# A change to a kernel

A Trainium2 kernel in Tile for eight cores. Each change is traced through the code before it is run; then its result is given, and at the end why.

## The inputs

From the reference program:

~~~python
kernel_name = 'mk_adj_ffn_d2_adj_r2_089a06'
~~~

The reference program's inputs, by name, type and shape, before any split over the cores:

~~~text
x: bfloat16 [128, 128, 128]
adj: bfloat16 [128, 128]
L0_gnn_W: bfloat16 [128, 128]
L0_gnn_a: bfloat16 [256, 1]
L0_ffn_gate_w: bfloat16 [128, 16]
L0_ffn_gate_b: bfloat16 [16]
L0_ffn_w1: bfloat16 [16, 128, 256]
L0_ffn_w2: bfloat16 [16, 128, 256]
L0_ffn_w3: bfloat16 [16, 256, 128]
L1_gnn_w1_loop: bfloat16 [128, 128]
L1_gnn_w1_neigh: bfloat16 [128, 128]
L1_gnn_b1: bfloat16 [128]
L1_gnn_w2_loop: bfloat16 [128, 128]
L1_gnn_w2_neigh: bfloat16 [128, 128]
L1_gnn_b2: bfloat16 [128]
L1_ffn_weight: bfloat16 [1, 8, 128, 128]
L1_ffn_proj_w: bfloat16 [8, 128]
L1_ffn_proj_b: bfloat16 [8]
L1_ffn_scale: bfloat16 [1, 1, 128]
~~~

## The kernel

This version passes the check below.

~~~python
import concourse.bass as bass
import concourse.tile as tile
from concourse import mybir
F32 = mybir.dt.float32
F16 = mybir.dt.float16
BF = mybir.dt.bfloat16
I32 = mybir.dt.int32
U32 = mybir.dt.uint32
ALU = mybir.AluOpType
ACT = mybir.ActivationFunctionType
AX = mybir.AxisListType
PE = mybir.EngineType.PE
NB = 16
NG = 4
CW = 32
NT1 = 80
MT = 48
def input_shard_spec():
    return {"x": (("core_a", "core_b", "hbm"), None, None)}
def kernel(tc, ins, outs):
    nc = tc.nc
    out = outs[0]
    V, S, P, G, SY = nc.vector, nc.scalar, nc.tensor, nc.gpsimd, nc.sync
    xs_d = nc.dram_tensor("xsort", [NT1 * 128, 128], BF)
    ys_d = nc.dram_tensor("ysort", [NT1 * 128, 128], BF)
    x3_d = nc.dram_tensor("x3d", [2048, 128], F32)
    ps_d = nc.dram_tensor("posd", [2048], I32)
    mx_d = nc.dram_tensor("mx", [MT * 128, 128], F16)
    my_d = nc.dram_tensor("my", [MT * 128, 128], BF)
    with tc.sbuf_pool(name="const", bufs=1) as cp, \
            tc.sbuf_pool(name="big", bufs=1) as bp, \
            tc.sbuf_pool(name="work", bufs=2) as wp, \
            tc.psum_pool(name="pa", bufs=2) as pa, \
            tc.psum_pool(name="pb", bufs=2) as pb_, \
            tc.psum_pool(name="pc", bufs=2) as pc_, \
            tc.psum_pool(name="ta", bufs=1) as ta, \
            tc.psum_pool(name="tb", bufs=1) as tb, \
            tc.sbuf_pool(name="lp", bufs=1) as lp:
        def ps(shape, dt=F32, st=0):
            return (pa, pb_, pc_)[st].tile(shape, dt, name=f"ps{st}", tag=f"ps{st}")
        def pst(shape, dt=F16, st=0):
            if st == 2:
                return ps(shape, dt, 2)
            return (ta, tb)[st].tile(shape, dt, name=f"pt{st}", tag=f"pt{st}")
        def wt(shape, dt, name, st, bufs=1):
            return wp.tile(shape, dt, name=f"{name}{st}", tag=f"{name}{st}", bufs=bufs)
        ident16 = cp.tile([128, 128], F16, name="ident16")
        identb = cp.tile([128, 128], BF, name="identb")
        ident32 = cp.tile([128, 128], F32, name="ident32")
        ones_b = cp.tile([128, 128], BF, name="ones_b")
        tri = cp.tile([128, 128], BF, name="tri")
        G.memset(ident32[:], 0.0)
        G.affine_select(out=ident32[:], in_=ident32[:], compare_op=ALU.not_equal, fill=1.0, base=0,
                        pattern=[[-1, 128]], channel_multiplier=1)
        V.tensor_copy(ident16[:], ident32[:])
        V.tensor_copy(identb[:], ident32[:])
        G.memset(ones_b[:], 1.0)
        G.affine_select(out=tri[:], in_=ones_b[:], compare_op=ALU.is_gt, fill=0.0, base=0,
                        pattern=[[1, 128]], channel_multiplier=-1)
        ecol = cp.tile([128, 8, 16], F32, name="ecol")
        G.iota(ecol[:], pattern=[[0, 8], [1, 16]], base=0, channel_multiplier=0, allow_small_or_imprecise_dtypes=True)
        tie = cp.tile([128, 8, 16], F32, name="tie")
        V.tensor_scalar(tie[:], ecol[:], -(2.0 ** -22), None, ALU.mult)
        ones16 = cp.tile([128, 256], F32, name="ones16")
        G.memset(ones16[:], 1.0)
        iota = cp.tile([128, 256], BF, name="iota")
        G.iota(iota[:], pattern=[[1, 256]], base=0, channel_multiplier=0, allow_small_or_imprecise_dtypes=True)
        jidx = cp.tile([128, 1], F32, name="jidx")
        G.iota(jidx[:], pattern=[[1, 1]], base=0, channel_multiplier=1, allow_small_or_imprecise_dtypes=True)
        onesrow = cp.tile([1, 128], BF, name="onesrow")
        G.memset(onesrow[:], 1.0)
        xin = bp.tile([128, NB, 128], BF, name="xin")
        for g in range(NG):
            (SY if g % 2 == 0 else S).dma_start(xin[:, 4 * g:4 * g + 4, :], ins["x"][4 * g:4 * g + 4, :, :].rearrange("b n d -> n b d"))
        adj = cp.tile([128, 128], BF, name="adj")
        SY.dma_start(adj[:], ins["adj"][:, :])
        W0 = cp.tile([128, 128], BF, name="W0")
        S.dma_start(W0[:], ins["L0_gnn_W"][:, :])
        avec = cp.tile([128, 2], BF, name="avec")
        S.dma_start(avec[:], ins["L0_gnn_a"][:, :].rearrange("(k p) o -> p (k o)", k=2))
        stab = bp.tile([128, 256, 128], BF, name="stab")
        gw = cp.tile([128, 16], BF, name="gw")
        SY.dma_start(gw[:], ins["L0_ffn_gate_w"][:, :])
        gb = cp.tile([1, 16], BF, name="gb")
        SY.dma_start(gb[:], ins["L0_ffn_gate_b"][:].unsqueeze(0))
        g1l = cp.tile([128, 128], BF, name="g1l")
        g1n = cp.tile([128, 128], BF, name="g1n")
        g2w = cp.tile([128, 256], BF, name="g2w")
        g2h = cp.tile([128, 256], BF, name="g2h")
        b1 = cp.tile([128, 1], BF, name="b1")
        b1f = cp.tile([128, 1], F32, name="b1f")
        b2 = cp.tile([1, 128], BF, name="b2")
        b2h = cp.tile([1, 128], BF, name="b2h")
        SY.dma_start(g1l[:], ins["L1_gnn_w1_loop"][:, :])
        SY.dma_start(g1n[:], ins["L1_gnn_w1_neigh"][:, :])
        SY.dma_start(g2w[:, 0:128], ins["L1_gnn_w2_loop"][:, :])
        SY.dma_start(g2w[:, 128:256], ins["L1_gnn_w2_neigh"][:, :])
        SY.dma_start(b1[:], ins["L1_gnn_b1"][:].unsqueeze(1))
        SY.dma_start(b2[:], ins["L1_gnn_b2"][:].unsqueeze(0))
        V.tensor_copy(b1f[:], b1[:])
        V.tensor_scalar(g2h[:], g2w[:], 0.5, None, ALU.mult)
        V.tensor_scalar(b2h[:], b2[:], 0.5, None, ALU.mult)
        cbi = cp.tile([8, 256], I32, name="cbi")
        G.iota(cbi[:], pattern=[[1, 256]], base=0, channel_multiplier=0)
        prt = cp.tile([8, 1], I32, name="prt")
        G.iota(prt[:], pattern=[[1, 1]], base=0, channel_multiplier=1)
        V.tensor_tensor(cbi[:], cbi[:], prt[:, 0:1].broadcast_to([8, 256]), ALU.arith_shift_right)
        V.tensor_scalar(cbi[:], cbi[:], 1, None, ALU.bitwise_and)
        bits = cp.tile([8, 256], BF, name="bits")
        V.tensor_copy(bits[:], cbi[:])
        pw = cp.tile([8, 128], BF, name="pw")
        SY.dma_start(pw[:], ins["L1_ffn_proj_w"][:, :])
        pb = cp.tile([1, 8], BF, name="pb")
        SY.dma_start(pb[:], ins["L1_ffn_proj_b"][:].unsqueeze(0))
        scal = cp.tile([1, 128], BF, name="scal")
        SY.dma_start(scal[:], ins["L1_ffn_scale"][0])
        _p1p = tc.sbuf_pool(name="p1p", bufs=1, reuse_waits="tile")
        p1p = _p1p.__enter__()
        wall = p1p.tile([128, 16, 768], BF, name="wall")
        SY.dma_start(wall[:, :, 0:256], ins["L0_ffn_w1"][:].rearrange("e d h -> d e h"))
        SY.dma_start(wall[:, :, 256:512], ins["L0_ffn_w2"][:].rearrange("e d h -> d e h"))
        for k in range(2):
            SY.dma_start(wall[:, :, 512 + 128 * k:640 + 128 * k], ins["L0_ffn_w3"][:, k * 128:(k + 1) * 128, :].rearrange("e p o -> p e o"))
        wf = wall[:].rearrange("p e f -> p (e f)")
        zero = cp.tile([128, 1024], BF, name="zero")
        V.memset(zero[:], 0.0)
        for z in range(6):
            SY.dma_start(mx_d[:, :].rearrange("(p a) f -> p (a f)", p=128)[:, z * 1024:(z + 1) * 1024], zero[:].bitcast(F16))
        t = pst([128, 128], BF)
        P.transpose(t[:, 0:8], pw[:], identb[0:8, 0:8])
        pwT = cp.tile([128, 8], BF, name="pwT")
        V.tensor_copy(pwT[:], t[:, 0:8])
        t = pst([128, 128], BF)
        P.transpose(t[:], adj[:], identb[:])
        adjT = cp.tile([128, 128], BF, name="adjT")
        V.tensor_copy(adjT[:], t[:])
        mneg = cp.tile([128, 4, 128], BF, name="mneg")
        for k in range(4):
            V.tensor_scalar(mneg[:, k, :], adj[:], 0.0, -1e30, ALU.is_equal, ALU.mult)
        t = pst([128, 128], BF)
        P.transpose(t[:], W0[:], identb[:])
        WT = cp.tile([128, 128], BF, name="WT")
        V.tensor_copy(WT[:], t[:])
        q = ps([128, 2])
        P.matmul(q[:], lhsT=WT[:], rhs=avec[:], start=True, stop=True)
        wa = cp.tile([128, 2], F32, name="wa")
        V.tensor_copy(wa[:], q[:])
        wa1 = cp.tile([128, 1], F16, name="wa1")
        V.tensor_copy(wa1[:], wa[:, 0:1])
        wa2r = cp.tile([128, 128], F16, name="wa2r")
        V.tensor_scalar(wa2r[:], ones_b[:], wa[:, 1:2], None, ALU.mult)
        q = ps([128, 128])
        P.matmul(q[:], lhsT=onesrow[:], rhs=scal[:], start=True, stop=True)
        scb = cp.tile([128, 128], F32, name="scb")
        V.tensor_copy(scb[:], q[:])
        x1 = bp.tile([128, NB, 128], F32, name="x1")
        def rsqrt(dst, var, n, st):
            ve = wt([128, n], F32, "ve", st)
            V.tensor_scalar(ve[:], var, 1e-5, None, ALU.add)
            sh = wt([128, n], I32, "sh", st)
            V.tensor_scalar(sh[:], ve[:].bitcast(I32), 1, None, ALU.arith_shift_right)
            yi = wt([128, n], I32, "yi", st)
            V.tensor_scalar(yi[:], sh[:], -1.0, float(0x5f3759df), ALU.mult, ALU.add)
            y = yi[:].bitcast(F32)
            for it in range(2):
                a = wt([128, n], F32, "na", st)
                V.tensor_tensor(a[:], y, y, ALU.mult)
                V.scalar_tensor_tensor(a[:], a[:], -0.5, ve[:], ALU.mult, ALU.mult)
                o = dst if it == 1 else wt([128, n], F32, "ny", st)
                V.scalar_tensor_tensor(o[:], a[:], 1.5, y, ALU.add, ALU.mult)
                y = o[:]
        def layernorm(src, dst, mv, st):
            rstd = wt([128, 4], F32, "rstd", st)
            nmr = wt([128, 4], F32, "nmr", st)
            for k in range(4):
                st6 = wt([128, 6], F32, "st6", st, 4)
                V.bn_stats(st6[:], src[:, k, :])
                V.bn_aggr(mv[:, k, :], st6[:])
            rsqrt(rstd, mv[:, :, 1], 4, st)
            V.scalar_tensor_tensor(nmr[:], mv[:, :, 0], -1.0, rstd[:], ALU.mult, ALU.mult)
            for k in range(4):
                if k % 2 == 0:
                    V.tensor_scalar(dst[:, k, :], src[:, k, :], mv[:, k, 0:1], rstd[:, k:k + 1], ALU.subtract, ALU.mult)
                else:
                    S.activation(dst[:, k, :], src[:, k, :], ACT.Identity, bias=nmr[:, k:k + 1], scale=rstd[:, k:k + 1])
            return nmr
        def transp(src, dst, dt, idt, st):
            t = pst([128, 4, 128], dt, st)
            for k in range(4):
                P.transpose(t[:, k, :], src[:, k, :], idt[:])
            S.copy(dst[:], t[:])
        def signs(lo, hi):
            for o in range(lo, hi):
                if o % 16 == 0:
                    fw = lp.tile([8, 128, 32], BF, name="fw", bufs=2, offset=0)
                    SY.dma_start(fw[:], ins["L1_ffn_weight"][0][:, :, 2 * o:2 * o + 32])
                q = ps([128, 2, 256], st=2)
                for k in range(2):
                    P.matmul(q[:, k, :], lhsT=fw[:, :, 2 * (o % 16) + k], rhs=bits[:], start=True, stop=True)
                S.activation(stab[:, :, 2 * o:2 * o + 2].rearrange("p c k -> p k c"), q[:], ACT.Sign)
        def gat(g):
            sl = slice(4 * g, 4 * g + 4)
            st = g % 2
            xn = wt([128, 4, 128], F16, "xn", st)
            mv = wt([128, 4, 2], F32, "mv", st)
            layernorm(xin[:, sl, :], xn, mv, st)
            xnT = wt([128, 4, 128], F16, "xnT", st)
            transp(xn, xnT, F16, ident16, st)
            wh = lp.tile([128, 4, 128], F16, name="wh", bufs=2, offset=16384)
            pw_ = ps([128, 4, 128], st=st)
            for k in range(4):
                P.matmul(pw_[:, k, :], lhsT=xnT[:, k, :], rhs=W0[:], start=True, stop=True)
            S.copy(wh[:], pw_[:])
            p1 = ps([128, 4], st=st)
            for k in range(4):
                P.matmul(p1[:, k:k + 1], lhsT=xnT[:, k, :], rhs=wa1[:], start=True, stop=True)
            pe = ps([128, 4, 128], st=st)
            P.matmul(pe[:].rearrange("p a b -> p (a b)"), lhsT=wa2r[:], rhs=xnT[:].rearrange("p a b -> p (a b)"), start=True, stop=False)
            P.matmul(pe[:].rearrange("p a b -> p (a b)"), lhsT=identb[:], rhs=mneg[:].rearrange("p a b -> p (a b)"), start=False, stop=True)
            s1 = wt([128, 4], F32, "s1", st)
            V.tensor_copy(s1[:], p1[:])
            m2 = wt([128, 4], F32, "m2", st)
            V.tensor_reduce(m2[:], pe[:], axis=AX.X, op=ALU.max)
            zm = wt([128, 4], F32, "zm", st)
            V.tensor_tensor(zm[:], s1[:], m2[:], ALU.add)
            nm = wt([128, 4], F32, "nm", st)
            V.scalar_tensor_tensor(nm[:], zm[:], 0.2, zm[:], ALU.mult, ALU.max)
            V.tensor_scalar(nm[:], nm[:], -1.0, None, ALU.mult)
            c1 = wt([128, 4], F32, "c1", st)
            V.tensor_tensor(c1[:], s1[:], nm[:], ALU.add)
            c2 = wt([128, 4], F32, "c2", st)
            V.scalar_tensor_tensor(c2[:], s1[:], 0.2, nm[:], ALU.mult, ALU.add)
            e1 = lp.tile([128, 4, 128], F16, name="e1", bufs=2, offset=18432)
            e2 = lp.tile([128, 4, 128], F16, name="e2", bufs=2, offset=20480)
            p = lp.tile([128, 4, 128], F16, name="p", bufs=2, offset=22528)
            for k in range(4):
                S.activation(e1[:, k, :], pe[:, k, :], ACT.Exp, bias=c1[:, k:k + 1], scale=1.0)
                S.activation(e2[:, k, :], pe[:, k, :], ACT.Exp, bias=c2[:, k:k + 1], scale=0.2)
            V.tensor_tensor(p[:], e1[:], e2[:], ALU.max)
            pT = lp.tile([128, 4, 128], F16, name="pT", bufs=2, offset=24576)
            transp(p, pT, F16, ident16, st)
            ri = wt([128, 4], F32, "ri", st)
            prs = ps([128, 4], st=st)
            for k in range(4):
                P.matmul(prs[:, k:k + 1], lhsT=pT[:, k, :], rhs=ones_b[:, 0:1], start=True, stop=True)
            V.reciprocal(ri[:], prs[:])
            po = ps([128, 4, 128], st=st)
            for k in range(4):
                P.matmul(po[:, k, :], lhsT=pT[:, k, :], rhs=wh[:, k, :], start=True, stop=True)
            for k in range(4):
                res = V.scalar_tensor_tensor(x1[:, 4 * g + k, :], po[:, k, :], ri[:, k:k + 1], xin[:, 4 * g + k, :], ALU.mult, ALU.add)
            return res
        def fill(last):
            for z in range(10):
                f = SY.dma_start(xs_d[:, :].rearrange("(p a) f -> p (a f)", p=128)[:, z * 1024:(z + 1) * 1024], zero[:])
                tc.add_manual_dep(f.ins, last.ins.name, mybir.DependencyInfo(mybir.DependencyClass.Sync, mybir.DependencyReason.DATA),
                                  reason="not in the way of the first loads")
        def extra(dst, cnt, sh, shape, nm):
            i = wt(shape, I32, nm + "i", 2)
            V.tensor_scalar(i[:], cnt, 1.0, 1.0, ALU.max, ALU.subtract)
            j = wt(shape, I32, nm + "j", 2)
            V.tensor_scalar(j[:], i[:], sh, None, ALU.logical_shift_right)
            V.tensor_copy(dst[:], j[:])
        def bc3(ap):
            return ap.unsqueeze(2).broadcast_to([128, 8, 16])
        pos = [bp.tile([128, 2, 8], U32, name=f"pos{h}") for h in range(2)]
        pr = [bp.tile([128, 2, 8], F32, name=f"pr{h}") for h in range(2)]
        sc = []
        n0 = bp.tile([128, 16], F32, name="n0")
        nb0 = bp.tile([128, 16], F32, name="nb0")
        de0 = bp.tile([128, 16], F32, name="de0")
        inc = bp.tile([128, 2, 16], F32, name="inc")
        def route(h):
            xns = p1p.tile([128, 8, 128], F16, name="xns", tag="xns", bufs=2)
            pl = ps([128, 8, 16], st=2)
            for g in range(2):
                t0 = 8 * h + 4 * g
                mv = wt([128, 4, 2], F32, "mv", 2)
                xn = xns[:, 4 * g:4 * g + 4, :]
                layernorm(x1[:, t0:t0 + 4, :], xn, mv, 2)
                xnT = wt([128, 4, 128], F16, "xnT", 2)
                transp(xn, xnT, F16, ident16, 2)
                for k in range(4):
                    P.matmul(pl[:, 4 * g + k, :], lhsT=xnT[:, k, :], rhs=gw[:], start=True, stop=False)
                    P.matmul(pl[:, 4 * g + k, :], lhsT=onesrow[:], rhs=gb[:], start=False, stop=True)
            lg = p1p.tile([128, 8, 16], F32, name="lg", bufs=2)
            V.tensor_tensor(lg[:], pl[:], tie[:], ALU.add)
            mx = p1p.tile([128, 8, 8], F32, name="mx", bufs=2)
            for k in range(8):
                V.max(mx[:, k, :], lg[:, k, :])
            selm = p1p.tile([128, 8, 16], BF, name="selm", bufs=2)
            V.tensor_tensor(selm[:], lg[:], bc3(mx[:, :, 1]), ALU.is_ge)
            oh1 = p1p.tile([128, 8, 16], F32, name="oh1", bufs=2)
            V.tensor_tensor(oh1[:], lg[:], bc3(mx[:, :, 0]), ALU.is_ge)
            oh2 = p1p.tile([128, 8, 16], F32, name="oh2", bufs=2)
            V.tensor_tensor(oh2[:], selm[:], oh1[:], ALU.subtract)
            dv = wt([128, 8], F32, "dv", 2)
            V.tensor_tensor(dv[:], mx[:, :, 0], mx[:, :, 1], ALU.subtract)
            th = wt([128, 8], F32, "th", 2)
            S.activation(th[:], dv[:], ACT.Tanh, scale=0.5)
            V.tensor_scalar(pr[h][:, 0, :], th[:], 0.5, 0.5, ALU.mult, ALU.add)
            V.tensor_scalar(pr[h][:, 1, :], th[:], -0.5, 0.5, ALU.mult, ALU.add)
            rk = ps([128, 9, 16], st=2)
            for b in range(9):
                for b2 in range(b):
                    P.matmul(rk[:, b, :], lhsT=ones_b[:], rhs=selm[:, b2, :], start=(b2 == 0), stop=(b == 8 and b2 == 7))
                if b < 8:
                    P.matmul(rk[:, b, :], lhsT=tri[:], rhs=selm[:, b, :], start=(b == 0), stop=True)
            de = wt([128, 16], F32, "mde", 2)
            ge = p1p.tile([128, 8, 16], F32, name="mge", bufs=2)
            if h == 0:
                V.tensor_copy(n0[:], rk[:, 8, :])
                rkt = rk
                extra(nb0, n0[:], 7, [128, 16], "mx")
                V.tensor_tensor_scan(inc[:, 0, :], ones16[:, 0:16], nb0[:], 0.0, ALU.mult, ALU.add)
                V.tensor_tensor(de[:], inc[:, 0, :], nb0[:], ALU.subtract)
                V.tensor_tensor(de[:], de[:], ecol[:, 0, :], ALU.subtract)
                V.tensor_scalar(de0[:], de[:], 128.0, float(15 * 128), ALU.mult, ALU.add)
                V.scalar_tensor_tensor(ge[:], rkt[:, 0:8, :], 128.0, de0[:].unsqueeze(1).broadcast_to([128, 8, 16]), ALU.is_ge, ALU.mult)
            else:
                rkt = wp.tile([128, 9, 16], F32, name="rkt", bufs=1)
                V.tensor_tensor(rkt[:], rk[:], n0[:].unsqueeze(1).broadcast_to([128, 9, 16]), ALU.add)
                dl = wt([128, 16], F32, "mdl", 2)
                extra(dl, rkt[:, 8, :], 7, [128, 16], "mx")
                V.tensor_tensor(dl[:], dl[:], nb0[:], ALU.subtract)
                V.tensor_tensor_scan(inc[:, 1, :], ones16[:, 0:16], dl[:], inc[:, 0, 15:16], ALU.mult, ALU.add)
                V.tensor_tensor(de[:], inc[:, 1, :], dl[:], ALU.subtract)
                V.tensor_tensor(de[:], de[:], nb0[:], ALU.subtract)
                V.tensor_tensor(de[:], de[:], ecol[:, 0, :], ALU.subtract)
                V.tensor_scalar(de[:], de[:], 128.0, float(15 * 128), ALU.mult, ALU.add)
                V.tensor_tensor(de[:], de[:], de0[:], ALU.subtract)
                thr = wt([128, 16], F32, "thr", 2)
                V.tensor_scalar(thr[:], nb0[:], 128.0, 128.0, ALU.mult, ALU.add)
                g2 = wp.tile([128, 8, 16], F32, name="g2", bufs=1)
                V.tensor_tensor(g2[:], rkt[:, 0:8, :], thr[:].unsqueeze(1).broadcast_to([128, 8, 16]), ALU.is_ge)
                V.tensor_tensor(g2[:], g2[:], de[:].unsqueeze(1).broadcast_to([128, 8, 16]), ALU.mult)
                V.scalar_tensor_tensor(ge[:], rkt[:, 0:8, :], 128.0, de0[:].unsqueeze(1).broadcast_to([128, 8, 16]), ALU.is_ge, ALU.mult)
                V.tensor_tensor(ge[:], ge[:], g2[:], ALU.add)
            V.scalar_tensor_tensor(ge[:], ecol[:], 128.0, ge[:], ALU.mult, ALU.add)
            V.tensor_tensor(ge[:], rkt[:, 0:8, :], ge[:], ALU.add)
            for k, o in ((0, oh1), (1, oh2)):
                V.tensor_tensor(o[:], o[:], ge[:], ALU.mult)
                pf = wt([128, 8], F32, "pf", 2)
                V.tensor_reduce(pf[:], o[:], axis=AX.X, op=ALU.add)
                si = wt([128, 8], I32, "si", 2)
                V.tensor_scalar(si[:], pf[:], float(MT * 128 - 1), None, ALU.min)
                sj = wt([128, 8], I32, "sj", 2)
                V.tensor_scalar(sj[:], si[:], 127, None, ALU.bitwise_and)
                V.tensor_scalar(si[:], si[:], 7, None, ALU.logical_shift_right)
                V.scalar_tensor_tensor(pos[h][:, k, :], sj[:], float(MT), si[:], ALU.mult, ALU.add)
            for b in range(8):
                for k in range(2):
                    i = G.indirect_dma_start(out=mx_d[:, :], out_offset=bass.IndirectOffsetOnAxis(ap=pos[h][:, k, b:b + 1], axis=0),
                                             in_=xns[:, b, :], in_offset=None)
                    for j in sc:
                        tc.declare_no_dep(i.ins, j.ins, reason="distinct rows")
                    sc.append(i)
        def experts():
            bcx = wp.tile([32, 1], F32, name="bcx", bufs=1)
            ge0 = wp.tile([32, 1], F32, name="ge0", bufs=1)
            jk = p1p.tile([32, 32], F32, name="jkx", bufs=1)
            V.tensor_scalar(jk[:], inc[0:32, :, :].rearrange("p a b -> p (a b)"), jidx[0:32, 0:1], 0.0, ALU.is_le, ALU.add, accum_out=bcx[:])
            V.tensor_scalar(ge0[:], inc[0:32, 0, 15:16], jidx[0:32, 0:1], -16.0, ALU.is_le, ALU.mult)
            V.tensor_tensor(bcx[:], bcx[:], ge0[:], ALU.add)
            V.tensor_scalar(bcx[:], bcx[:], 15.0, 768.0, ALU.min, ALU.mult)
            qb = ps([1, 32], st=2)
            P.transpose(qb[:], bcx[:], ident32[0:32, 0:32])
            tab = bp.tile([1, 32], I32, name="tab")
            V.tensor_copy(tab[:], qb[:])
            NT = 47
            mxv = mx_d[:, :].rearrange("(p t) f -> p t f", t=MT)
            myv = my_d[:, :].rearrange("(p t) f -> p t f", t=MT)
            vals = []
            for c in range(8):
                n = min(4, 31 - 4 * c)
                _, v = nc.values_load_multi_w_load_instructions(
                    tab[0:1, 4 * c:4 * c + n], engines=[mybir.EngineType.SP], min_val=0, max_val=15 * 768,
                    skip_runtime_bounds_check_because="min() bounds the table")
                vals += v
            ch, blk = {}, {}
            def chunk(c):
                n = min(4, NT - 4 * c)
                if c % 4 == 0:
                    ch["xg"] = p1p.tile([128, 16, 128], F16, name="xg", tag="xg", bufs=2)
                    SY.dma_start(ch["xg"][:], mxv[:, 4 * c:4 * c + 16, :])
                t = pst([128, 4, 128], F16, c % 2)
                for k in range(n):
                    P.transpose(t[:, k, :], ch["xg"][:, 4 * (c % 4) + k, :], ident16[:])
                xT = p1p.tile([128, 4, 128], F16, name="xT", tag="xT", bufs=2)
                V.tensor_copy(xT[:, 0:n, :], t[:, 0:n, :])
                return xT
            def up(i):
                c, k = divmod(i, 4)
                if k == 0:
                    ch[c] = chunk(c)
                if c < 4:
                    w = wall[:, i, :]
                else:
                    stg = p1p.tile([128, 768], BF, name="stg", tag="stg", bufs=4)
                    SY.dma_start(stg[:], wf[:, bass.ds(vals[i - 16], 768)])
                    w = stg[:]
                qh = ps([128, 4, 128], st=i % 2)
                for m in range(4):
                    P.matmul(qh[:, m, :], lhsT=w[:, 128 * m:128 * m + 128], rhs=ch[c][:, k, :], start=True, stop=True)
                sil = p1p.tile([128, 2, 128], F32, name="sil", bufs=3)
                S.activation(sil[:], qh[:, 0:2, :], ACT.Silu)
                hid = p1p.tile([128, 2, 128], BF, name="hid", bufs=3)
                V.tensor_tensor(hid[:], qh[:, 2:4, :], sil[:], ALU.mult)
                blk[i] = w, hid
            def down(i):
                c, k = divmod(i, 4)
                if k == 0:
                    ch["qy"] = ps([128, 4, 128], st=2)
                w, hid = blk[i]
                for m in range(2):
                    P.matmul(ch["qy"][:, k, :], lhsT=hid[:, m, :], rhs=w[:, 512 + 128 * m:640 + 128 * m], start=(m == 0), stop=(m == 1))
                if k == 3 or i == NT - 1:
                    yv = p1p.tile([128, 4, 128], BF, name="myv", bufs=2)
                    S.copy(yv[:, 0:k + 1, :], ch["qy"][:, 0:k + 1, :])
                    G.dma_start(myv[:, 4 * c:4 * c + k + 1, :], yv[:, 0:k + 1, :])
            for i in range(NT + 2):
                if i < NT:
                    up(i)
                if i >= 2:
                    down(i - 2)
        def combine(h):
            for b in range(8):
                for k in range(2):
                    yg = p1p.tile([128, 128], BF, name="yg", tag="yg", bufs=6)
                    G.indirect_dma_start(out=yg[:], out_offset=None, in_=my_d[:, :],
                                         in_offset=bass.IndirectOffsetOnAxis(ap=pos[h][:, k, b:b + 1], axis=0))
                    V.scalar_tensor_tensor(x1[:, 8 * h + b, :], yg[:], pr[h][:, k, b:b + 1], x1[:, 8 * h + b, :], ALU.mult, ALU.add)
        pow2 = cp.tile([128, 4, 8], F32, name="pow2")
        for e in range(8):
            V.memset(pow2[:, :, e], float(1 << e))
        mv4 = bp.tile([128, NB, 2], F32, name="mv4")
        codes = bp.tile([128, NB], F32, name="codes")
        x3 = x1
        oh = lp.tile([128, NB, 256], BF, name="oh", offset=16384)
        xsg = lp.tile([128, NB, 128], BF, name="xsg", offset=24576)
        ygt, mine = xsg, xin
        posi = bp.tile([128, NB], U32, name="posi")
        posg = bp.tile([128, NB], U32, name="posg")
        stf = stab[:].rearrange("p c o -> p (c o)")
        def gnn(g):
            sl = slice(4 * g, 4 * g + 4)
            st = g % 2
            xn = wt([128, 4, 128], F16, "xn", st)
            mv = wt([128, 4, 2], F32, "mv", st)
            layernorm(x1[:, sl, :], xn, mv, st)
            V.scalar_tensor_tensor(x1[:, sl, :].rearrange("p a b -> p (a b)"), xn[:].rearrange("p a b -> p (a b)"), 0.5,
                                   x1[:, sl, :].rearrange("p a b -> p (a b)"), ALU.mult, ALU.add)
            xnT = wt([128, 4, 128], F16, "xnT", st)
            transp(xn, xnT, F16, ident16, st)
            q1 = ps([128, 4, 128], st=st)
            for k in range(4):
                P.matmul(q1[:, k, :], lhsT=xnT[:, k, :], rhs=g1n[:], start=True, stop=True)
            n1 = wt([128, 4, 128], BF, "n1", st)
            S.copy(n1[:], q1[:])
            q2 = ps([128, 4, 128], st=st)
            for k in range(4):
                P.matmul(q2[:, k, :], lhsT=g1l[:], rhs=xnT[:, k, :], start=True, stop=False)
                P.matmul(q2[:, k, :], lhsT=n1[:, k, :], rhs=adjT[:], start=False, stop=True)
            h1 = wt([128, 4, 128], BF, "h1", st)
            S.activation(h1[:], q2[:], ACT.Relu, bias=b1f[:], scale=1.0)
            q3 = ps([128, 4, 128], st=st)
            for k in range(4):
                P.matmul(q3[:, k, :], lhsT=h1[:, k, :], rhs=g2h[:, 128:256], start=True, stop=True)
            n2 = wt([128, 4, 128], BF, "n2", st)
            S.copy(n2[:], q3[:])
            q4 = ps([128, 4, 128], st=st)
            for k in range(4):
                P.matmul(q4[:, k, :], lhsT=h1[:, k, :], rhs=g2h[:, 0:128], start=True, stop=False)
                P.matmul(q4[:, k, :], lhsT=onesrow[:], rhs=b2h[:], start=False, stop=False)
                P.matmul(q4[:, k, :], lhsT=adjT[:], rhs=n2[:, k, :], start=False, stop=True)
            V.scalar_tensor_tensor(x1[:, sl, :].rearrange("p a b -> p (a b)"), q4[:].rearrange("p a b -> p (a b)"), 0.0,
                                   x1[:, sl, :].rearrange("p a b -> p (a b)"), ALU.max, ALU.add)
            xn = wt([128, 4, 128], F16, "xn", st)
            layernorm(x1[:, sl, :], xn, mv4[:, sl, :], st)
            xnT = wt([128, 4, 128], F16, "xnT", st)
            transp(xn, xnT, F16, ident16, st)
            V.tensor_scalar(mv4[:, sl, 1], mv4[:, sl, 0], -1.0, None, ALU.mult)
            for k in range(4):
                S.activation(xsg[:, 4 * g + k, :], x1[:, 4 * g + k, :], ACT.Sign, bias=mv4[:, 4 * g + k, 1:2], scale=1.0)
            pz = ps([128, 4, 8], st=st)
            for k in range(4):
                P.matmul(pz[:, k, :], lhsT=xnT[:, k, :], rhs=pwT[:], start=True, stop=False)
                P.matmul(pz[:, k, :], lhsT=onesrow[:], rhs=pb[:], start=False, stop=True)
            gt = wt([128, 4, 8], F32, "gt", st)
            V.scalar_tensor_tensor(gt[:], pz[:], 0.0, pow2[:], ALU.is_gt, ALU.mult)
            V.tensor_reduce(codes[:, sl], gt[:], axis=AX.X, op=ALU.add)
            SY.dma_start(x3_d[512 * g:512 * g + 512, :].rearrange("(b n) d -> n b d", n=128), x1[:, sl, :])
            SY.dma_start(x3[:, sl, :], x3_d[512 * g:512 * g + 512, :].rearrange("(p k) d -> p k d", k=4))
        inl = bp.tile([128, 256], F32, name="inl")
        cum = lp.tile([128, NB, 256], BF, name="cum", offset=0)
        def onehot(g):
            for b in range(4 * g, 4 * g + 4):
                V.tensor_scalar(oh[:, b, :], iota[:], codes[:, b:b + 1], None, ALU.is_equal)
                if b == 0:
                    G.memset(cum[:, 0, :], 0.0)
                else:
                    (G if g < 3 else V).tensor_tensor(cum[:, b, :], cum[:, b - 1, :], oh[:, b - 1, :], ALU.add)
        def sort():
            qc = ps([128, 256], st=2)
            P.matmul(qc[:], lhsT=ones_b[:], rhs=cum[:, NB - 1, :], start=True, stop=False)
            P.matmul(qc[:], lhsT=ones_b[:], rhs=oh[:, NB - 1, :], start=False, stop=True)
            m0 = wt([128, 256], F32, "m0", 2)
            extra(m0, qc[:], 5, [128, 256], "cx")
            V.tensor_tensor_scan(inl[:], ones16[:], m0[:], 0.0, ALU.mult, ALU.add)
            x4 = wt([1, 256], BF, "x4", 2)
            V.tensor_tensor(m0[0:1, :], inl[0:1, :], m0[0:1, :], ALU.subtract)
            V.tensor_scalar(x4[:], m0[0:1, :], 2048.0, None, ALU.mult)
            rnk = wt([128, NB], F32, "rnk", 2)
            scat = []
            for b in range(NB):
                qp = ps([128, 256], st=b % 3)
                P.matmul(qp[:], lhsT=tri[:], rhs=oh[:, b, :], start=True, stop=False)
                P.matmul(qp[:], lhsT=ones_b[:], rhs=cum[:, b, :], start=False, stop=False)
                P.matmul(qp[:], lhsT=onesrow[:], rhs=x4[:], start=False, stop=True)
                jk = wt([128, 256], BF, "jk", 2, 2)
                V.scalar_tensor_tensor(jk[:], qp[:], 1.0, oh[:, b, :], ALU.mult, ALU.mult, accum_out=rnk[:, b:b + 1])
                if b % 4 < 3:
                    continue
                g = b // 4
                sl = slice(4 * g, 4 * g + 4)
                def ti(nm):
                    return wt([128, 4], I32, nm, 2, 2)
                vi, rb, x0, ci, qi = ti("vi"), ti("rb"), ti("x0"), ti("ci"), ti("qi")
                V.tensor_copy(vi[:], rnk[:, sl])
                V.tensor_scalar(rb[:], vi[:], 5, 63, ALU.logical_shift_right, ALU.bitwise_and)
                V.tensor_scalar(x0[:], vi[:], 11, None, ALU.logical_shift_right)
                V.tensor_scalar(vi[:], vi[:], 31, None, ALU.bitwise_and)
                V.tensor_tensor(x0[:], x0[:], rb[:], ALU.add)
                V.scalar_tensor_tensor(x0[:], x0[:], 255.0, codes[:, sl], ALU.add, ALU.subtract)
                V.scalar_tensor_tensor(x0[:], rb[:], 1.0, x0[:], ALU.is_ge, ALU.mult)
                V.tensor_tensor(ci[:], x0[:], codes[:, sl], ALU.add)
                V.tensor_scalar(qi[:], ci[:], 3, 5, ALU.bitwise_and, ALU.logical_shift_left)
                V.tensor_tensor(qi[:], qi[:], vi[:], ALU.add)
                V.tensor_scalar(ci[:], ci[:], 2, None, ALU.logical_shift_right)
                V.scalar_tensor_tensor(posi[:, sl], qi[:], float(NT1), ci[:], ALU.mult, ALU.add)
                for b2 in range(4 * g, 4 * g + 4):
                    i = G.indirect_dma_start(out=xs_d[:, :], out_offset=bass.IndirectOffsetOnAxis(ap=posi[:, b2:b2 + 1], axis=0),
                                             in_=xsg[:, b2, :], in_offset=None)
                    for j in scat:
                        tc.declare_no_dep(i.ins, j.ins, reason="distinct rows")
                    scat.append(i)
        def binary():
            bc = wt([64, 1], F32, "bc", 2)
            jk = wt([64, 256], BF, "jk2", 2)
            V.tensor_scalar(jk[:], inl[0:64, :], jidx[0:64, 0:1], 0.0, ALU.is_le, ALU.add, accum_out=bc[:])
            V.tensor_scalar(bc[:], bc[:], 255.0, 128.0, ALU.min, ALU.mult)
            qb = ps([1, 64], st=2)
            P.transpose(qb[:], bc[:], ident32[0:64, 0:64])
            bcR = bp.tile([1, 64], I32, name="bcR")
            V.tensor_copy(bcR[:], qb[:])
            for g in range(NG):
                gs = slice(4 * g, 4 * g + 4)
                SY.dma_start(ps_d[512 * g:512 * g + 512].rearrange("(b n) -> n b", n=128), posi[:, gs].bitcast(I32))
                SY.dma_start(posg[:, gs].bitcast(I32), ps_d[512 * g:512 * g + 512].rearrange("(p k) -> p k", k=4))
            xsv = xs_d[:, :].rearrange("(p t) f -> p t f", t=NT1)
            ysv = ys_d[:, :].rearrange("(p t) f -> p t f", t=NT1)
            for c in range(NT1 // 4):
                if c % 4 == 0:
                    xss = lp.tile([128, 16, 128], BF, name="xss", bufs=3, offset=0)
                    SY.dma_start(xss[:], xsv[:, 4 * c:4 * c + 16, :])
                t = pst([128, 4, 128], BF, c % 2)
                for k in range(4):
                    P.transpose(t[:, k, :], xss[:, 4 * (c % 4) + k, :], identb[:])
                xst = wt([128, 512], BF, "xst", 0, 3)
                (V.tensor_copy if c % 2 == 0 else S.copy)(xst[:], t[:].rearrange("p a b -> p (a b)"))
                if c >= 16:
                    yo = lp.tile([32, 4, 4, 128], BF, name="yo", offset=12288)
                    for k in range(4):
                        py = ps([32, 4, 128], st=(c + k) % 3)
                        j = 16 * (c - 16) + 4 * k
                        _, vals = nc.values_load_multi_w_load_instructions(
                            bcR[0:1, j:j + 4], engines=[PE], min_val=0, max_val=255 * 128,
                            skip_runtime_bounds_check_because="min() bounds the table")
                        for q in range(4):
                            b = 4 * k + q
                            P.matmul(py[:, q, :], lhsT=xst[:, CW * b:CW * b + CW], rhs=stf[:, bass.ds(vals[q], 128)], start=True, stop=True)
                        (S.copy if k % 2 == 0 else V.tensor_copy)(yo[:, k, :, :], py[:])
                    for q in range(4):
                        SY.dma_start(ysv[32 * q:32 * q + 32, 4 * c:4 * c + 4, :], yo[:, :, q, :])
                    continue
                py = ps([128, 4, 128], st=c % 3)
                for k in range(4):
                    for q in range(4):
                        b = 4 * k + q
                        P.matmul(py[CW * q:CW * q + CW, k, :], lhsT=xst[:, CW * b:CW * b + CW], rhs=stab[:, 16 * c + b, :], start=True, stop=True,
                                 tile_position=(0, CW * q))
                yv = wt([128, 4, 128], BF, "yv", 0, 2)
                (S.copy if c % 2 == 0 else V.tensor_copy)(yv[:], py[:])
                SY.dma_start(ysv[:, 4 * c:4 * c + 4, :], yv[:])
            for b in range(NB):
                G.indirect_dma_start(out=ygt[:, b, :], out_offset=None, in_=ys_d[:, :],
                                     in_offset=bass.IndirectOffsetOnAxis(ap=posg[:, b:b + 1], axis=0))
                tmp = wt([128, 128], F32, "tmp", 0, 2)
                V.tensor_tensor(tmp[:], ygt[:, b, :], scb[:], ALU.mult)
                V.tensor_tensor(mine[:, b, :], tmp[:], x3[:, b, :], ALU.add)
        gat(0)
        gat(1)
        signs(0, 32)
        route(0)
        gat(2)
        last = gat(3)
        signs(32, 64)
        route(1)
        fill(last)
        experts()
        combine(0)
        combine(1)
        _p1p.__exit__(None, None, None)
        for g in range(NG):
            gnn(g)
            onehot(g)
        sort()
        binary()
        _ep = tc.sbuf_pool(name="ep", bufs=1, reuse_waits="tile")
        ep = _ep.__enter__()
        every = ep.tile([128, NG, 8, 512], BF, name="every")
        with tc.collective(replica_groups=[list(range(8))], shared_outs=[every[:]], sems=NG) as cc:
            for g in range(NG):
                cc.remote_dma_broadcast_einops(every[:, g, :, :], mine[:, 4 * g:4 * g + 4, :].rearrange("p a b -> p (a b)"),
                                               remote_sem=cc.sems[g], repeat="R p f -> S p R f")
            for g in range(NG):
                cc.wait_inc(cc.sems[g], 16, acquire=[every[:, g, :, :]])
        for g in range(NG):
            (SY if g % 2 == 0 else S).dma_start(
                out[:, :, :].rearrange("(r g b) n d -> g r (b n d)", r=8, g=NG)[g].rearrange("r (p f) -> p r f", p=128),
                every[:, g, :, :])
        _ep.__exit__(None, None, None)
~~~

## The check

Each version is built for the chip and then run in the instruction-level simulator with its race detector on. The run must end, and the outputs must be finite and agree with the reference within bounds. A version can fail by a data race, a semaphore race, a deadlock, NaN or inf, wrong values, a read of memory that it has not written, or a refusal by the build. The simulator fills memory that was never written with NaN and refuses most reads of bytes that still belong to an earlier tile. Tile gives a tile its slot at its first write; tiles of one tag take their slots in the order in which the code first writes them, while other ready work may be reordered; a deadlock over slots is found when the kernel is built.

## Change 1, to the kernel above

~~~diff
--- before.py
+++ after.py
@@ -32,7 +32,8 @@
             tc.sbuf_pool(name="work", bufs=2) as wp, \
             tc.psum_pool(name="pa", bufs=2) as pa, \
             tc.psum_pool(name="pb", bufs=2) as pb_, \
-            tc.psum_pool(name="pc", bufs=2) as pc_, \
+            tc.psum_pool(name="pc", bufs=1) as pc_, \
+            tc.psum_pool(name="sg", bufs=1) as sg, \
             tc.psum_pool(name="ta", bufs=1) as ta, \
             tc.psum_pool(name="tb", bufs=1) as tb, \
             tc.sbuf_pool(name="lp", bufs=1) as lp:
@@ -194,7 +195,7 @@
                 if o % 16 == 0:
                     fw = lp.tile([8, 128, 32], BF, name="fw", bufs=2, offset=0)
                     SY.dma_start(fw[:], ins["L1_ffn_weight"][0][:, :, 2 * o:2 * o + 32])
-                q = ps([128, 2, 256], st=2)
+                q = sg.tile([128, 2, 256], F32, name="sg", tag="sg")
                 for k in range(2):
                     P.matmul(q[:, k, :], lhsT=fw[:, :, 2 * (o % 16) + k], rhs=bits[:], start=True, stop=True)
                 S.activation(stab[:, :, 2 * o:2 * o + 2].rearrange("p c k -> p k c"), q[:], ACT.Sign)
@@ -279,7 +280,7 @@
                 xn = xns[:, 4 * g:4 * g + 4, :]
                 layernorm(x1[:, t0:t0 + 4, :], xn, mv, 2)
                 xnT = wt([128, 4, 128], F16, "xnT", 2)
-                transp(xn, xnT, F16, ident16, 2)
+                transp(xn, xnT, F16, ident16, g % 2)
                 for k in range(4):
                     P.matmul(pl[:, 4 * g + k, :], lhsT=xnT[:, k, :], rhs=gw[:], start=True, stop=False)
                     P.matmul(pl[:, 4 * g + k, :], lhsT=onesrow[:], rhs=gb[:], start=False, stop=True)
@@ -600,14 +601,13 @@
                 V.tensor_tensor(mine[:, b, :], tmp[:], x3[:, b, :], ALU.add)
         gat(0)
         gat(1)
-        signs(0, 32)
         route(0)
         gat(2)
         last = gat(3)
-        signs(32, 64)
         route(1)
         fill(last)
         experts()
+        signs(0, 64)
         combine(0)
         combine(1)
         _p1p.__exit__(None, None, None)
~~~

### Trace

1. The diff, in order.
 - `pc` goes from bufs=2 to bufs=1, and a new pool `sg` (bufs=1) opens. Tag `ps2` now has one bank.
 - `signs` takes `q` from `sg`, [128,2,256] F32, tag `sg`.
 - `route` transposes with `g % 2` instead of 2, so it uses `pt0`/`pt1` instead of `ps2`.
 - `signs(0, 32)` and `signs(32, 64)` leave their places, and one `signs(0, 64)` follows `experts()`. It touches `fw`, `stab`, SY, PE and ACT.

2. PSUM total. Before: 2+2+2+1+1 = 8 banks. After: pa 2, pb 2, pc 1, sg 1, ta 1, tb 1 = 8. The Trainium skill's PSUM page gives 8 banks of 2 KiB. `sg` needs 2*256*4 = 2048 bytes, exactly one bank. The largest `ps` tile, [128,4,128] F32, is also 2048. The space fits.

3. Can `ps2` with one slot hang in `route`? `pl = ps([128, 8, 16], st=2)` is first written at g=0, k=0, and is held until `V.tensor_tensor(lg[:], pl[:], tie[:], ALU.add)`. At g=1 the old transpose would have asked for a second `ps2` while `pl` was live. The new call goes to `(ta, tb)[st]`: g=0 to `pt0`, g=1 to `pt1`, each freed by `S.copy(dst[:], t[:])`. The next `ps2` tile is `rk`, whose matmuls need `selm`, computed from `lg` after the last read of `pl`. No tile waits on its own successor here.

4. `rk` for h=0 is aliased by `rkt = rk` and read until `V.tensor_tensor(ge[:], rkt[:, 0:8, :], ge[:], ALU.add)`. Until then only vector work on SBUF and `rk` occurs, with no new `ps2`. `route(1)`'s `pl` waits for that read. For h=1 `rk` is freed after the copy into SBUF `rkt`.

5. The other `ps2` users. In `experts`, `qb` is read by `V.tensor_copy(tab[:], qb[:])`. Then `qy` is taken at k=0 and copied at k=3; `down(0..3)` fills it, `down(4)` takes the next, and the last group ends at i=46 with k=2. `up` uses `i % 2`, never 2. In `sort`, `qc` is read by `extra(m0, ...)`, and `qp` at b=2 needs `x4`, which comes from `m0`; so `qc` is finished first. b=5, 8, 11, 14 each follow the `jk` read of the previous one. In `binary`, `qb` is read into `bcR`, and each `py` at st=2 is copied out before the next. Two live `ps2` tiles are never required together.

6. New pressure on `pt0`/`pt1`. Order on `pt0`: gat(0) two tiles, route(0) g=0, gat(2) two tiles, then route(1). route(0) needs only `x1` from gat(0) and gat(1), all earlier. Each of `route`'s tiles is emptied by an ACT copy into `xnT2`, whose readers are the `pl` matmuls. `pl`'s slot is `ps2`, which never waits on gat(2). There is no cycle.

7. `signs` at its new place: o=0, 16, 32, 48 load `fw` (128*32*2 = 8192 bytes, bufs 2, bytes 0..16383 of `lp`). o=31 reads index 2*15+1 = 31, inside 32. The load at o=32 waits for the first slot's readers, o=0..15, which need only `bits`, `sg` and ACT. `stab` receives columns 0..127 for o=0..63, so all of it is written. First reader: `stab[:, 16 * c + b, :]` in `binary`, later in the code.

8. Does moved `fw` meet `cum` (bytes 0..8191) or `xss`? `cum` is first written in `onehot(0)`, needing `codes`, then gnn, then combine, then the expert output. `signs` stands before combine in the code and depends on none of it. Its loads are ready early, and program order puts `fw` before `cum` on those bytes. `wh`, `e1`, `oh` start at 16384, beyond `fw`.

9. SY queue: in the code, the `fw` loads now sit behind the `stg` loads. The third `fw` load may hold SY until ACT finishes sign 15; ACT's preceding expert work needs only earlier SY loads. The later `x3_d` transfers come after. Nothing circles back.

10. The two halves of `q` each use start=True in one bank. Clearing the bits removes no data, and neither half accumulates, so both survive. `sg` passes from PE to ACT by Tile's dependencies; o=1 waits for sign 0, and no bank is shared with another live tile. Legality is unchanged: PE writes F32 to PSUM, ACT reads it.

11. Weighing: the riskiest access is the single `ps2` bank while `pl` is live, closed by `transp(xn, xnT, F16, ident16, g % 2)`. Second is the late `fw` before `cum`, closed by code order and the chain through `codes`. The forecast is a pass.

Verdict before the run: it passes the check (chance of passing: 88 in 100).

### Result

The version passed the check.

## Why change 1 passed

A near version deadlocked:

~~~text
concourse.bass_interp.DeadlockException: Deadlock detected!
Tile ps2_567 (needed by I-568, InstMatmult from kernel.py::191) is waiting for a slot of tag 'ps2' (without tag= or offset=, a tile's tag is its name) of pool 'pc' (bufs=1); all of that tag's slots are held by ps2_480.
If the tiles on a line above must be live at the same time, raise bufs= for their tag or give some of them another tag.
Core 0, ins I-569, InstMatmult from kernel.py::191 deadlocked waiting for instruction I-568, InstMatmult from kernel.py::191 to start in instruction I-569
[cut]
~~~

From that version to this one:

~~~diff
--- before.py
+++ after.py
@@ -281,5 +281,5 @@
                 layernorm(x1[:, t0:t0 + 4, :], xn, mv, 2)
                 xnT = wt([128, 4, 128], F16, "xnT", 2)
-                transp(xn, xnT, F16, ident16, 2)
+                transp(xn, xnT, F16, ident16, g % 2)
                 for k in range(4):
                     P.matmul(pl[:, 4 * g + k, :], lhsT=xnT[:, k, :], rhs=gw[:], start=True, stop=False)
~~~

The change leaves tag `ps2` of pool `pc` with one slot. The place most exposed is `route`: `pl = ps([128, 8, 16], st=2)` is first written at g=0 and stays live until `V.tensor_tensor(lg[:], pl[:], tie[:], ALU.add)`, which needs the columns written at g=1. Those matmuls need `xnT` of g=1, so a g=1 transpose asking for a second `ps2` slot would wait on `pl`, and `pl` on the transpose.

`transp(xn, xnT, F16, ident16, g % 2)` sends the transposes to `pt0` and `pt1`, each emptied by `S.copy(dst[:], t[:])`.

The near version differs only there, with `transp(xn, xnT, F16, ident16, 2)`. `pst` with st=2 returns `ps(shape, dt, 2)`. Its message says `ps2_567` waits for tag `ps2` of `pc` (bufs=1), all slots held by `ps2_480`; by the hunk headers line 191 is the `P.transpose` line of `transp`, and the only `ps2` tile that cannot be finished while such a transpose waits is `pl` at g=1, so these are the g=1 transpose tile and `pl`.

The rule comes from the message: tiles live together need as many slots. The remaining `ps2` users in `experts`, `sort` and `binary` each finish reading before the next first write. `signs` has its own bank in `sg`, and the banks total 2+2+1+1+1+1 = 8, the limit on the PSUM page of the Trainium skill. `signs(0, 64)` still writes all of `stab` before `binary` reads it.

On a chip. No chip run of this version is shown, and a pass in the simulator leaves that open.

The trace in hindsight. The forecast was right. Step 3 decided it: it named `pl` as live across g=1 and sent the new transposes to `pt0` and `pt1`; step 11 quoted the transpose line that the near version lacks.

Step 5 is false in "`qc` is finished first" as argued for b=2: the `qp` at b=2 needs `x4` only in its third matmul, while `tri` and `ones_b` matmuls could start earlier. What orders it is the single slot: `qp` waits until `extra(m0, qc[:], ...)` has read `qc`, a read that needs no `qp`. The conclusion stands.

Step 8, and step 11 after it, are false in the chain through `codes`: the first write of `cum` is `G.memset(cum[:, 0, :], 0.0)`, which needs no `codes`. What keeps it behind `fw` is only that the code uses those bytes for `fw` first, so the memset waits for the readers of `fw`. Step 8 also puts `e1` at 16384; its offset is 18432, still beyond `fw`.

Step 9 is off by one: the third `fw` load waits for the matmuls of o=15, the last readers of the first slot, and these wait for sign 14 to free `sg`, not for sign 15.

The pass settles the slot doubts of steps 3 to 6 and, for the checker, the `fw` and `cum` overlap of step 8; step 9's queue order also builds and ends.

To carry over. When a PSUM tag is cut to one slot, list every tile of that tag and check that none is still live, awaiting a later write or read, when another of the tag is first written; follow helper calls whose argument picks the tag.
